# A change to a kernel

A Trainium2 kernel in Tile for eight cores. Each change is traced through the code before it is run; then its result is given, and at the end why.

## The inputs

From the reference program:

~~~python
kernel_name = 'mk_seq_preln_d1_jaxref_r8_90a8a0'
~~~

The reference program's inputs, by name, type and shape, before any split over the cores:

~~~text
L0_attn_hidden_states: bfloat16 [4, 512, 512]
L0_attn_Wq: bfloat16 [4096, 512]
L0_attn_Wk: bfloat16 [1024, 512]
L0_attn_Wv: bfloat16 [1024, 512]
L0_attn_Wo: bfloat16 [512, 4096]
L0_attn_Wg: bfloat16 [4096, 512]
L0_attn_Win: bfloat16 [32, 512]
L0_attn_dt_bias: bfloat16 [32]
L0_attn_A_log_bias: bfloat16 [32]
L0_attn_gnorm_w: bfloat16 [128]
L0_ffn_W: bfloat16 [512, 512]
L0_ffn_b: bfloat16 [512]
L0_ffn_Wq: bfloat16 [256, 512]
L0_ffn_Wk: bfloat16 [256, 512]
L0_ffn_A: bfloat16 [8, 16, 512]
L0_ffn_Bm: bfloat16 [8, 512, 16]
~~~

## The kernel

This version passes the check below.

~~~python
import numpy as np
import concourse.bass as bass
from concourse import mybir
from contextlib import ExitStack
F32 = mybir.dt.float32
BF = mybir.dt.bfloat16
FH = mybir.dt.float16
AF = mybir.ActivationFunctionType
OP = mybir.AluOpType
AX = mybir.AxisListType
GROUPS = [list(range(8))]
RANK = ("core_a", "core_b", "hbm")
NLE = "natural_log_exp_and_others"
def input_shard_spec():
    return {
        "L0_attn_hidden_states": (None, RANK, None),
        "L0_attn_Wq": (RANK, None),
        "L0_attn_Wk": (RANK, None),
        "L0_attn_Wv": (RANK, None),
        "L0_attn_Wg": (RANK, None),
        "L0_attn_Wo": (None, RANK),
        "L0_attn_Win": (RANK, None),
        "L0_attn_dt_bias": (RANK,),
        "L0_attn_A_log_bias": (RANK,),
        "L0_ffn_W": (RANK, None),
        "L0_ffn_Wq": (RANK, None),
        "L0_ffn_Wk": (RANK, None),
        "L0_ffn_A": (RANK, None, None),
        "L0_ffn_Bm": (RANK, None, None),
    }
def _bf16(a):
    import ml_dtypes
    return np.ascontiguousarray(a).astype(ml_dtypes.bfloat16)
def _tables():
    l = np.arange(512, dtype=np.float32)
    inv = (1.0 / 10000.0 ** (np.arange(0, 128, 2, dtype=np.float32) / 128)).astype(np.float32)
    ang = (inv[:, None] * l[None, :]).astype(np.float32)
    cos = np.concatenate([np.cos(ang), np.cos(ang)], 0)
    sin = np.concatenate([-np.sin(ang), np.sin(ang)], 0)
    rope = np.stack([cos, sin], 1).astype(np.float16)
    eye = np.eye(128, dtype=np.float32)
    one = np.ones((128, 128), np.float32)
    tri = np.triu(one)
    low = np.tril(one, -1)
    f32 = np.stack([eye, tri, low, one, -tri], 1)
    bft = _bf16(np.concatenate([eye, one / 128], 1))
    k = np.arange(64)
    j = np.arange(128)
    dl = np.ones((80, 256), np.float16)
    dl[:64, :128] = np.minimum(j, 64)[None, :] == k[:, None] + 1
    dl[:64, 128:] = j[None, :] - 64 == k[:, None]
    dr = np.zeros((80, 4, 128), np.float16)
    dr[:64, :, :64] = np.where(k[:, None] + 1 > k[None, :], -60000.0, 0.0)[:, None, :]
    dr[:64, :, 64:] = np.where(k[:, None] > k[None, :], -60000.0, 0.0)[:, None, :]
    for s in range(2):
        for h in range(4):
            dr[72 + s * 4 + h, h] = 1.0
    dtab = np.concatenate([dl, dr.reshape(80, 512)], 1)
    return rope, f32, bft, eye.astype(np.float16), dtab
def kernel(tc, ins, outs):
    nc = tc.nc
    ins = {k: v[tuple(slice(None) for _ in v.shape)] for k, v in ins.items()}
    E_ = mybir.EngineType
    with tc.manual_schedule(engines={E_.PE, E_.Activation, E_.DVE, E_.SP, E_.Pool}):
        _body(tc, nc, ins, outs[0])
def _body(tc, nc, ins, out):
    x = ins["L0_attn_hidden_states"]
    rope_np, f32_np, bft_np, eyeh_np, dt_np = _tables()
    rope_d = nc.inline_tensor(rope_np, name="ropetab")
    f_d = nc.inline_tensor(f32_np, name="f32tab")
    b_d = nc.inline_tensor(bft_np, name="bftab")
    h_d = nc.inline_tensor(eyeh_np, name="eyeh")
    d_d = nc.inline_tensor(dt_np, name="decaytab")
    def act(o, i, f, **kw):
        return nc.scalar.activation(out=o, in_=i, func=f, **kw)
    tt = nc.vector.tensor_tensor
    mm = nc.tensor.matmul
    NG = dict(skip_group_check=True)
    with ExitStack() as es:
        const = es.enter_context(tc.sbuf_pool(name="const", bufs=1))
        big = es.enter_context(tc.sbuf_pool(name="big", bufs=1))
        work = es.enter_context(tc.sbuf_pool(name="work", bufs=2))
        dram = es.enter_context(tc.tile_pool(name="dram", bufs=1, space=bass.MemoryType.DRAM))
        ps = es.enter_context(tc.psum_pool(name="ps", bufs=1))
        BANKS = {"A": 4, "py": 2, "pm": 2}
        def psum(tag, shape, dt=F32, name="pt"):
            return ps.tile(shape, dt, name=name, tag=tag, bufs=BANKS[tag])
        esA = ExitStack()
        pa = esA.enter_context(tc.sbuf_pool(name="phaseA", bufs=1))
        nc.scalar.preload_act_table_set(NLE)
        xo = [big.tile([128, 512], BF, name=f"xo{p}") for p in range(2)]
        for p in range(2):
            nc.sync.dma_start(out=xo[p][:], in_=x[2 * p : 2 * p + 2].rearrange("b q c -> (b q) c"))
        eyeh = const.tile([128, 128], FH, name="eyeh")
        nc.scalar.dma_start(out=eyeh[:], in_=h_d[:])
        ct = const.tile([128, 256], BF, name="ct")
        nc.sync.dma_start(out=ct[:], in_=b_d[:])
        ident = ct[:, 0:128]
        ones_m = ct[:, 128:256]
        wraw = big.tile([128, 16, 512], BF, name="wraw", tag="E")
        wq, wg, wkv = wraw[:, 0:4, :], wraw[:, 4:8, :], wraw[:, 12:14, :]
        win = pa.tile([4, 512], BF, name="win")
        nc.sync.dma_start(out=wkv[:, 0, :], in_=ins["L0_attn_Wk"])
        nc.sync.dma_start(out=wkv[:, 1, :], in_=ins["L0_attn_Wv"])
        nc.sync.dma_start(out=win[:], in_=ins["L0_attn_Win"])
        nc.sync.dma_start(out=wq, in_=ins["L0_attn_Wq"].rearrange("(t p) c -> p t c", p=128))
        cs = const.tile([128, 2, 512], FH, name="cs")
        nc.sync.dma_start(out=cs[:], in_=rope_d[:])
        sm = const.tile([128, 8], BF, name="sm")
        nc.gpsimd.dma_start(out=sm[:, 0:4], in_=ins["L0_attn_dt_bias"].unsqueeze(0).to_broadcast([128, 4]))
        nc.gpsimd.dma_start(out=sm[:, 4:8], in_=ins["L0_attn_A_log_bias"].unsqueeze(0).to_broadcast([128, 4]))
        gnb = const.tile([128, 1], BF, name="gnb")
        nc.gpsimd.dma_start(out=gnb[:], in_=ins["L0_attn_gnorm_w"].unsqueeze(1))
        ft = const.tile([128, 5, 128], F32, name="ft")
        LW = pa.tile([80, 16, 256], FH, name="LW")
        BD = pa.tile([80, 16, 512], FH, name="BD")
        fa = pa.tile([16, 512], BF, name="fa")
        fb = pa.tile([128, 4, 16], BF, name="fb")
        bias = const.tile([128, 512], BF, name="bias")
        def late_loads():
            q = nc.gpsimd
            wraw2 = pa.tile([128, 8, 512], BF, name="wraw2", tag="xv")
            wo, fl = wraw2[:, 0:4, :], wraw2[:, 4, :]
            q.dma_start(out=wo, in_=ins["L0_attn_Wo"].rearrange("(t p) c -> p t c", p=128))
            q.dma_start(out=fl[0:64], in_=ins["L0_ffn_W"])
            q.dma_start(out=fl[64:96], in_=ins["L0_ffn_Wq"])
            q.dma_start(out=fl[96:128], in_=ins["L0_ffn_Wk"])
            q.dma_start(out=fa[:], in_=ins["L0_ffn_A"].rearrange("e r c -> (e r) c"))
            q.dma_start(out=fb[:], in_=ins["L0_ffn_Bm"].rearrange("e (t p) r -> p (e t) r", p=128))
            q.dma_start(out=bias[:], in_=ins["L0_ffn_b"].unsqueeze(0).to_broadcast([128, 512]))
            return wo, fl
        eps = const.tile([128, 1], F32, name="eps")
        nc.vector.memset(eps[:], 1e-5)
        one1 = const.tile([128, 1], F32, name="one1")
        nc.vector.memset(one1[:], 1.0)
        def ln_stats(src):
            st = work.tile([128, 6], F32, name="st")
            mv = work.tile([128, 2], F32, name="mv")
            nc.vector.bn_stats(out=st[:], in_=src)
            nc.vector.bn_aggr(out=mv[:], in_=st[:])
            lv = work.tile([128, 1], F32, name="lv")
            act(lv[:], mv[:, 1:2], AF.Ln, bias=eps[:, 0:1])
            rs = work.tile([128, 1], F32, name="rs")
            act(rs[:], lv[:], AF.Exp, scale=-0.5)
            return mv, rs
        def ln_apply(src, dst, mv, rs):
            nc.vector.tensor_scalar(
                out=dst, in0=src, scalar1=mv[:, 0:1], scalar2=rs[:, 0:1], op0=OP.subtract, op1=OP.mult
            )
        xnT = [big.tile([128, 8, 512], FH, name=f"xnT{p}", tag=f"xnT{p}") for p in range(2)]
        lns = [ln_stats(xo[p][:]) for p in range(2)]
        snds = []
        for p in range(2):
            xn = work.tile([128, 512], FH, name="xn")
            ln_apply(xo[p][:], xn[:], *lns[p])
            pt = psum("A", [128, 4, 128], FH, name="pxt")
            for kt in range(4):
                nc.tensor.transpose(out=pt[:, kt, :], in_=xn[:, kt * 128 : kt * 128 + 128], identity=eyeh[:])
            snd = work.tile([128, 512], FH, name="snd")
            nc.vector.tensor_copy(out=snd[:], in_=pt[:].rearrange("p a b -> p (a b)"))
            snds.append(snd)
        def bcasts(items):
            with tc.collective(
                replica_groups=GROUPS, shared_outs=[d for d, _, _ in items], sems=len(items)
            ) as cc:
                incs = [
                    cc.remote_dma_broadcast_einops(d, s_, remote_sem=sem, repeat=pat)
                    for (d, s_, pat), sem in zip(items, cc.sems)
                ]
                for (d, _, _), sem, inc in zip(items, cc.sems, incs):
                    cc.wait_inc(sem, inc, acquire=[d])
        bcasts([(xnT[p][:], snds[p][:], "R p f -> S p R f") for p in range(2)])
        nc.gpsimd.dma_start(out=ft[:], in_=f_d[:])
        nc.gpsimd.dma_start(out=LW[:], in_=d_d[:, 0:256].unsqueeze(1).to_broadcast([80, 16, 256]))
        nc.gpsimd.dma_start(out=BD[:], in_=d_d[:, 256:768].unsqueeze(1).to_broadcast([80, 16, 512]))
        nc.gpsimd.dma_start(out=wg, in_=ins["L0_attn_Wg"].rearrange("(t p) c -> p t c", p=128))
        def xT(b, kt):
            o = kt * 128 + (b % 2) * 64
            return xnT[b // 2][:, :, o : o + 64]
        wqT = big.tile([128, 4, 512], BF, name="wqT")
        wgT = big.tile([128, 4, 512], BF, name="wgT")
        wkT = big.tile([128, 4, 128], BF, name="wkT")
        wvT = big.tile([128, 4, 132], BF, name="wvT")
        woT = big.tile([128, 4, 512], BF, name="woT")
        gnw = const.tile([128, 1], F32, name="gnw")
        def tr4(srcs, n=128, rows=128):
            p = psum("A", [n, 4, rows], BF, name="pw")
            for j, s in enumerate(srcs):
                nc.tensor.transpose(out=p[:, j, :], in_=s, identity=ct[0:rows, 0:rows])
            return p
        def kts(s):
            return [s[:, kt * 128 : kt * 128 + 128] for kt in range(4)]
        nc.vector.tensor_copy(out=wkT[:], in_=tr4(kts(wkv[:, 0, :]))[:])
        nc.vector.tensor_copy(out=wvT[:, :, 0:128], in_=tr4(kts(wkv[:, 1, :]))[:])
        nc.vector.tensor_copy(out=wvT[:, :, 128:132], in_=tr4(kts(win[:]), rows=4)[:])
        for kt in range(4):
            p = tr4([wq[:, t, kt * 128 : kt * 128 + 128] for t in range(4)])
            d = wqT[:, kt, :].rearrange("p (a b) -> p a b", a=4)
            if kt % 2:
                nc.vector.tensor_copy(out=d, in_=p[:])
            else:
                nc.scalar.copy(out=d, in_=p[:])
        nc.vector.tensor_copy(out=gnw[:], in_=gnb[:])
        def wg_tr(kt):
            p = tr4([wg[:, t, kt * 128 : kt * 128 + 128] for t in range(4)])
            nc.scalar.copy(out=wgT[:, kt, :].rearrange("p (a b) -> p a b", a=4), in_=p[:])
        def wo_tr(h):
            p = tr4([wo[:, t, h * 128 : h * 128 + 128] for t in range(4)])
            act(woT[:, h, :].rearrange("p (a b) -> p a b", a=4), p[:], AF.Copy, scale=gnw[:, 0:1])
        fs = pa.tile([128, 4, 144], BF, name="fs")
        fbs = pa.tile([16, 512], BF, name="fbs")
        fwT = big.tile([128, 8, 576], BF, name="fwT")
        bmT = big.tile([128, 512], BF, name="bmT")
        def ffn_tr():
            nc.scalar.copy(out=fs[:, :, 0:128], in_=tr4(kts(fl))[:])
            nc.scalar.copy(out=fs[:, :, 128:144], in_=tr4(kts(fa[:]), rows=16)[:])
            nc.scalar.copy(
                out=fbs[:], in_=tr4([fb[:, t, :] for t in range(4)], n=16)[:].rearrange("p a b -> p (a b)")
            )
        qT = big.tile([128, 4, 4, 512], FH, name="qT")
        kT = big.tile([128, 4, 512], FH, name="kT")
        vsb = big.tile([128, 16, 128], BF, name="vsb")
        ktok = big.tile([128, 16, 128], FH, name="ktok")
        dz = const.tile([128, 16, 4], F32, name="dz")
        def mm4(p, lts, b):
            for kt in range(4):
                mm(p, lhsT=lts(kt), rhs=xT(b, kt), start=kt == 0, stop=kt == 3)
        def swap(raw, n):
            swp = pa.tile([128, 4, 512], FH, name="swp", bufs=2)
            nc.sync.dma_start(out=swp[0:64, 0:n], in_=raw[64:128, 0:n])
            nc.sync.dma_start(out=swp[64:128, 0:n], in_=raw[0:64, 0:n])
            return swp
        def rope(dst, raw, swp, n):
            tt(out=dst, in0=raw[:, 0:n], in1=cs[:, 0:1, :].to_broadcast([128, n, 512]), op=OP.mult)
            yield
            tt(out=swp[:, 0:n], in0=swp[:, 0:n], in1=cs[:, 1:2, :].to_broadcast([128, n, 512]), op=OP.mult)
            tt(out=dst, in0=dst, in1=swp[:, 0:n], op=OP.add)
            yield
        def k_proj(pr, raw):
            for b in (2 * pr, 2 * pr + 1):
                p = psum("A", [128, 512], name="pk")
                mm4(p[:], lambda kt: wkT[:, kt, :], b)
                nc.scalar.copy(out=raw[:, b % 2, :], in_=p[:])
        def v_proj(b, xvf):
            for t2 in range(2):
                p = psum("A", [128, 2, 132], name="pv")
                for u in range(2):
                    t = 2 * t2 + u
                    for kt in range(4):
                        mm(
                            p[:, u, :], lhsT=xvf[:, 2 * kt + b % 2, 128 * t : 128 * t + 128], rhs=wvT[:, kt, :],
                            start=kt == 0, stop=kt == 3,
                        )
                c = 4 * b + 2 * t2
                nc.vector.tensor_copy(out=dz[:, c : c + 2, :], in_=p[:, :, 128:132])
                nc.scalar.copy(out=vsb[:, c : c + 2, :], in_=p[:, :, 0:128])
        def k_tok(b):
            p = psum("A", [128, 4, 128], FH, name="pkt")
            for t in range(4):
                nc.tensor.transpose(out=p[:, t, :], in_=kT[:, b, t * 128 : t * 128 + 128], identity=eyeh[:])
            nc.vector.tensor_copy(out=ktok[:, 4 * b : 4 * b + 4, :], in_=p[:])
        ea = const.tile([128, 4], F32, name="ea")
        act(ea[:], sm[:, 4:8], AF.Exp)
        kropes = []
        for pr in range(2):
            raw = pa.tile([128, 4, 512], FH, name="raw", bufs=2)
            xv = pa.tile([128, 8, 8, 64], FH, name="xv")
            xsrc = xnT[pr][:].rearrange("p r (k b q) -> p k b r q", b=2, q=64)
            xdst = xv[:].rearrange("p (k b) r q -> p k b r q", b=2)
            for b2 in range(2):
                nc.vector.tensor_copy(out=xdst[:, :, b2], in_=xsrc[:, :, b2])
            k_proj(pr, raw)
            swp = swap(raw, 2)
            r = rope(kT[:, 2 * pr : 2 * pr + 2, :], raw, swp, 2)
            xvf = xv[:].rearrange("p m r q -> p m (r q)")
            for b in (2 * pr, 2 * pr + 1):
                v_proj(b, xvf)
            next(r)
            kropes.append(r)
        raws = {}
        def q_proj(b, hs):
            if b not in raws:
                raws[b] = pa.tile([128, 4, 512], FH, name="raw", bufs=2)
            for h in hs:
                p = psum("A", [128, 512], name="pq")
                mm4(p[:], lambda kt: wqT[:, kt, h * 128 : h * 128 + 128], b)
                nc.scalar.copy(out=raws[b][:, h, :], in_=p[:])
        gsd = dram.tile([2, 16, 4, 3, 128], FH, name="gsd")
        egd = dram.tile([16, 4, 128], FH, name="egd")
        eG = big.tile([128, 16, 512], FH, name="eG")
        wdec = const.tile([128, 16, 4], F32, name="wdec")
        dec = const.tile([128, 16, 4], F32, name="dec")
        def c64(name):
            return pa.tile([128, 16, 4], F32, name=name)
        def decays():
            z = c64("z")
            tt(out=z[:], in0=dz[:], in1=sm[:, 0:4].unsqueeze(1).to_broadcast([128, 16, 4]), op=OP.add)
            az = c64("az")
            nc.vector.scalar_tensor_tensor(out=az[:], in0=z[:], scalar=-1.0, in1=z[:], op0=OP.mult, op1=OP.min)
            ez = c64("ez")
            act(ez[:], az[:], AF.Exp)
            lz = c64("lz")
            act(lz[:], ez[:], AF.Ln, bias=one1[:, 0:1])
            yield
            dt = c64("dt")
            nc.vector.scalar_tensor_tensor(out=dt[:], in0=z[:], scalar=0.0, in1=lz[:], op0=OP.max, op1=OP.add)
            dtc = c64("dtc")
            nc.vector.tensor_scalar_max(out=dtc[:], in0=dt[:], scalar1=1e-19)
            l3 = pa.tile([128, 2, 64], F32, name="l3")
            act(l3[:], dtc[:].rearrange("p a b -> p (a b)").unsqueeze(1).to_broadcast([128, 2, 64]), AF.Ln)
            g = c64("g")
            nc.vector.scalar_tensor_tensor(
                out=g[:], in0=dt[:], scalar=-1.0, in1=ea[:].unsqueeze(1).to_broadcast([128, 16, 4]),
                op0=OP.mult, op1=OP.mult,
            )
            g3 = pa.tile([128, 2, 64], F32, name="g3")
            nc.vector.tensor_scalar_max(
                out=g3[:], in0=g[:].rearrange("p a b -> p (a b)").unsqueeze(1).to_broadcast([128, 2, 64]), scalar1=-200.0
            )
            yield
            g3f = g3[:].rearrange("p a b -> p (a b)")
            l3f = l3[:].rearrange("p a b -> p (a b)")
            pg = psum("pm", [128, 4, 128], name="pgt")
            pt = pg[:, 3, :].rearrange("p (w a b) -> p w a b", w=2, b=4)
            mm(pg[:, 0, :], lhsT=g3f, rhs=ft[:, 1, :], start=True, stop=True, **NG)
            mm(pg[:, 1, :], lhsT=g3f, rhs=ft[:, 4, :], start=False, stop=False, **NG)
            mm(pg[:, 1, :], lhsT=l3f, rhs=ft[:, 0, :], start=False, stop=True, **NG)
            mm(pg[:, 3, 0:64], lhsT=ft[:, 2, :], rhs=g3[:, 0, :], start=False, stop=True, **NG)
            mm(pg[:, 3, 64:128], lhsT=ft[:, 3, :], rhs=g3[:, 0, :], start=False, stop=True, **NG)
            gs = pa.tile([128, 3, 128], FH, name="gs")
            nc.vector.tensor_copy(out=gs[:, 0:2], in_=pg[:, 0:2, :])
            tt(out=gs[64:128, 0:2], in0=pg[64:128, 0:2, :], in1=gs[64:128, 0:2], op=OP.subtract)
            wd = c64("wd")
            tt(out=wd[:], in0=l3[:, 0, :].rearrange("p (a b) -> p a b", b=4), in1=pt[:, 0], op=OP.add)
            nc.vector.tensor_copy(out=gs[:, 2], in_=gs[:, 1])
            eg = pa.tile([64, 128], FH, name="eg")
            act(eg[:], pg[0:64, 0, :], AF.Exp)
            act(dec[:], pt[:, 1], AF.Exp)
            act(wdec[:], wd[:], AF.Exp)
            nc.sync.dma_start(
                out=gsd[:].rearrange("s c h w i -> (s c h) (w i)"), in_=gs[:].rearrange("p w i -> p (w i)")
            )
            nc.sync.dma_start(out=egd[:].rearrange("c h i -> (c h) i"), in_=eg[:])
            yield
        def decay_loads():
            for s in range(2):
                r = 72 + s * 4
                nc.sync.dma_start(
                    out=LW[r : r + 4], in_=gsd[s, :, :, 1:3, :].rearrange("c h w i -> h c (w i)")
                )
            for h in range(4):
                nc.sync.dma_start(
                    out=BD[64 + 2 * h : 66 + 2 * h, :, h * 128 : h * 128 + 128], in_=gsd[:, :, h, 0, :]
                )
        def load_eG(pr):
            nc.sync.dma_start(
                out=eG[:, 8 * pr : 8 * pr + 8, :].rearrange("p c f -> p (c f)"),
                in_=egd[8 * pr : 8 * pr + 8].rearrange("c h i -> (c h i)").unsqueeze(0).to_broadcast([128, 4096]),
            )
        S = big.tile([128, 4, 3, 512], BF, name="S")
        xss = {}
        def xs_scale(b):
            for n in range(3):
                c = 4 * b + n
                xs = pa.tile([128, 4, 128], BF, name="xs", bufs=4)
                for h in range(4):
                    eng = nc.vector if h < 2 else nc.gpsimd
                    eng.tensor_scalar_mul(out=xs[:, h, :], in0=vsb[:, c, :], scalar1=wdec[:, c, h : h + 1])
                xss[c] = xs
        def states(b, n):
            c = 4 * b + n
            pc = psum("pm", [128, 4, 128], name="pc")
            mm(pc[:], lhsT=ktok[:, c, :], rhs=xss.pop(c)[:], start=True, stop=True)
            if n == 0:
                nc.scalar.copy(out=S[:, b, 0, :], in_=pc[:].rearrange("p a b -> p (a b)"))
            else:
                for h in range(4):
                    hs = slice(h * 128, h * 128 + 128)
                    nc.vector.scalar_tensor_tensor(
                        out=S[:, b, n, hs], in0=S[:, b, n - 1, hs], scalar=dec[:, c, h : h + 1],
                        in1=pc[:, h, :], op0=OP.mult, op1=OP.add,
                    )
        wo, fl = late_loads()
        chain = decays()
        next(chain)
        q_proj(0, range(0, 2))
        next(chain)
        next(kropes[0])
        next(kropes[1])
        q_proj(0, range(2, 4))
        next(chain)
        swp0 = swap(raws[0], 4)
        k_tok(0)
        k_tok(1)
        q_proj(1, range(0, 2))
        xs_scale(0)
        decay_loads()
        r0 = rope(qT[:, 0], raws[0], swp0, 4)
        next(r0)
        k_tok(2)
        k_tok(3)
        q_proj(1, range(2, 4))
        swp1 = swap(raws[1], 4)
        load_eG(0)
        next(r0)
        E = big.tile([128, 16, 4, 128], BF, name="E", tag="E")
        def decay(c):
            pd = psum("A", [128, 4, 128], name="pd")
            for a in range(2):
                sl = slice(64 * a, 64 * a + 64)
                mm(
                    pd[:, :, sl], lhsT=LW[:, c, 128 * a : 128 * a + 128],
                    rhs=BD[:, c, :].rearrange("p (h i) -> p h i", h=4)[:, :, sl], start=True, stop=True, **NG,
                )
            act(E[:, c], pd[:], AF.Exp)
        for n in range(4):
            q_proj(2, [n])
            if n < 2:
                wg_tr(2 * n)
                wg_tr(2 * n + 1)
            if n < 3:
                states(0, n)
            if n >= 2:
                for m in range(3):
                    decay(3 * (n - 2) + m)
        swp2 = swap(raws[2], 4)
        load_eG(1)
        r1 = rope(qT[:, 1], raws[1], swp1, 4)
        next(r1)
        next(r1)
        xs_scale(1)
        for n in range(4):
            q_proj(3, [n])
            for m in range(3):
                if 6 + 3 * n + m < 16:
                    decay(6 + 3 * n + m)
            if n >= 1:
                states(1, n - 1)
        swp3 = swap(raws[3], 4)
        r2 = rope(qT[:, 2], raws[2], swp2, 4)
        next(r2)
        next(r2)
        xs_scale(2)
        r3 = rope(qT[:, 3], raws[3], swp3, 4)
        gate = big.tile([128, 4, 4, 512], BF, name="gate")
        def scores(c):
            b, tk = c // 4, slice(c % 4 * 128, c % 4 * 128 + 128)
            psc = psum("pm", [128, 4, 128], name="psc")
            mm(psc[:], lhsT=kT[:, b, tk], rhs=qT[:, b, :, tk], start=True, stop=True)
            tt(out=E[:, c], in0=psc[:], in1=E[:, c], op=OP.mult)
            if c % 4:
                e = eG[:, c, :].rearrange("p (h i) -> p h i", h=4)
                nc.gpsimd.tensor_tensor(out=e, in0=qT[:, b, :, tk], in1=e, op=OP.mult)
        def gate_unit(u):
            b, h = u // 4, u % 4
            p = psum("A", [128, 512], name="pg")
            mm4(p[:], lambda kt: wgT[:, kt, h * 128 : h * 128 + 128], b)
            act(gate[:, b, h, :], p[:], AF.Silu)
            scores(u)
        def chunk_a(c):
            b, n = c // 4, c % 4
            py = psum("py", [128, 4, 128], name="py")
            mm(py[:], lhsT=vsb[:, c, :], rhs=E[:, c], start=True, stop=True, **NG)
            if n > 0:
                for h in range(4):
                    hs = slice(h * 128, h * 128 + 128)
                    mm(py[:, h, :], lhsT=S[:, b, n - 1, hs], rhs=eG[:, c, hs], start=False, stop=True, **NG)
            act(E[:, c], py[:], AF.Square)
            g = gate[:, b, :, n * 128 : n * 128 + 128]
            tt(out=g, in0=py[:], in1=g, op=OP.mult)
        rss, y2s, parts = {}, {}, {}
        def rstd(b):
            nc.scalar.preload_act_table_set(NLE)
            ms = psum("pm", [128, 16], name="ms")
            for n in range(4):
                for h in range(4):
                    m = 4 * n + h
                    mm(ms[:, m : m + 1], lhsT=E[:, 4 * b + n, h, :], rhs=ones_m[:, 0:1], start=True, stop=True, **NG)
            lr = work.tile([128, 16], F32, name="lr")
            act(lr[:], ms[:], AF.Ln, bias=eps[:, 0:1])
            rss[b] = work.tile([128, 16], BF, name="rss")
            act(rss[b][:], lr[:], AF.Exp, scale=-0.5)
        def chunk_c(c):
            b, n = c // 4, c % 4
            if n == 0:
                y2s[b] = pb.tile([128, 4, 4, 128], BF, name="y2")
            pr_ = psum("pm", [128, 4, 128], name="prr")
            for h in range(4):
                m = 4 * n + h
                mm(
                    pr_[:, h, :], lhsT=rss[b][:, m : m + 1].to_broadcast([128, 128]), rhs=ident,
                    start=True, stop=True, **NG,
                )
            g = gate[:, b, :, n * 128 : n * 128 + 128]
            y2 = y2s[b]
            for a in range(2):
                w16 = slice(16 * (2 * n + a), 16 * (2 * n + a) + 16)
                tt(
                    out=y2[:, :, :, w16],
                    in0=g[:, :, 64 * a : 64 * a + 64].rearrange("p h (t u) -> p h t u", u=16),
                    in1=pr_[:, :, 64 * a : 64 * a + 64].rearrange("p h (t u) -> p h t u", u=16),
                    op=OP.mult,
                )
        def wo_piece(b, t):
            if t == 0:
                parts[b] = pb.tile([128, 4, 512], BF, name="part")
            po = psum("A", [128, 512], name="po")
            for h in range(4):
                mm(po[:], lhsT=y2s[b][:, h, t, :], rhs=woT[:, h, :], start=h == 0, stop=h == 3)
            nc.scalar.copy(out=parts[b][:, t, :], in_=po[:])
        alls = [big.tile([128, 8, 512], BF, name=f"alls{p}", tag=f"xnT{p}") for p in range(2)]
        red = [big.tile([128, 512], BF, name=f"red{p}") for p in range(2)]
        def reduce_batch(b, part):
            dst = red[b // 2][64 * (b % 2) : 64 * (b % 2) + 64, :]
            with tc.collective(replica_groups=GROUPS, shared_outs=[dst], shared_ins=[part[:]], sems=1) as cc:
                (s,) = cc.sems
                inc = cc.remote_dma_broadcast_einops(
                    dst, part[:], remote_sem=s, reduce="R (S p) t c -> S (t p) c", op=OP.add
                )
                cc.wait_inc(s, inc, acquire=[dst], acquire_for_writing=[part[:]])
        yos = {}
        def ffn(pr):
            x2 = pb.tile([128, 512], F32, name="x2", bufs=1)
            tt(out=x2[:], in0=xo[pr][:], in1=red[pr][:], op=OP.add)
            mv, rs = ln_stats(x2[:])
            yield
            xn = pb.tile([128, 512], FH, name="xnf", bufs=1)
            ln_apply(x2[:], xn[:], mv, rs)
            pt_ = psum("A", [128, 4, 128], FH, name="pft")
            for kt in range(4):
                nc.tensor.transpose(out=pt_[:, kt, :], in_=xn[:, kt * 128 : kt * 128 + 128], identity=eyeh[:])
            xT_ = pb.tile([128, 4, 128], FH, name="xTf", bufs=1)
            nc.vector.tensor_copy(out=xT_[:], in_=pt_[:])
            tt(out=x2[:], in0=x2[:], in1=bias[:], op=OP.add)
            yield
            pqk = psum("A", [128, 8, 64], name="pqk")
            ph = psum("A", [128, 8, 16], name="ph")
            pw_ = psum("A", [128, 512], name="pwf")
            for kt in range(4):
                o = kt * 144
                mm(pqk[:], lhsT=xT_[:, kt, :], rhs=fwT[:, :, o + 64 : o + 128], start=kt == 0, stop=kt == 3)
            for kt in range(4):
                o = kt * 144
                mm(ph[:], lhsT=xT_[:, kt, :], rhs=fwT[:, :, o + 128 : o + 144], start=kt == 0, stop=kt == 3)
            for kt in range(4):
                o = kt * 144
                mm(pw_[:], lhsT=xT_[:, kt, :], rhs=fwT[:, :, o : o + 64], start=kt == 0, stop=False)
            ksb = pb.tile([128, 8, 32], F32, name="ksb", bufs=1)
            act(ksb[:], pqk[:, :, 32:64], AF.Copy)
            pr_ = pb.tile([128, 8, 32], F32, name="prod", bufs=1)
            tt(out=pr_[:], in0=pqk[:, :, 0:32], in1=ksb[:], op=OP.mult)
            sc = work.tile([128, 8], F32, name="scf")
            nc.vector.tensor_reduce(out=sc[:], in_=pr_[:], axis=AX.X, op=OP.add)
            mx = work.tile([128, 1], F32, name="mx")
            nc.vector.tensor_reduce(out=mx[:], in_=sc[:], axis=AX.X, op=OP.max)
            sc2 = work.tile([128, 8], F32, name="sc2")
            nc.vector.tensor_scalar(out=sc2[:], in0=sc[:], scalar1=mx[:, 0:1], scalar2=None, op0=OP.subtract)
            ex = work.tile([128, 8], F32, name="ex")
            sm_ = work.tile([128, 1], F32, name="smx")
            act(ex[:], sc2[:], AF.Exp, scale=float(1.0 / np.sqrt(32.0)), accum_out=sm_[:])
            yield
            rv = work.tile([128, 1], F32, name="rv")
            nc.vector.reciprocal(out=rv[:], in_=sm_[:])
            hw = pb.tile([128, 8, 16], BF, name="hw", bufs=1)
            nc.vector.scalar_tensor_tensor(
                out=hw[:], in0=ph[:], scalar=rv[:, 0:1], in1=ex[:].unsqueeze(2).to_broadcast([128, 8, 16]),
                op0=OP.mult, op1=OP.mult,
            )
            pht = psum("A", [128, 128], BF, name="pht")
            nc.tensor.transpose(out=pht[:], in_=hw[:].rearrange("p a b -> p (a b)"), identity=ident)
            hT = pb.tile([128, 128], BF, name="hT", bufs=1)
            nc.vector.tensor_copy(out=hT[:], in_=pht[:])
            yield
            mm(pw_[:], lhsT=hT[:], rhs=bmT[:], start=False, stop=True)
            yo = pb.tile([128, 512], BF, name="yo", bufs=1)
            tt(out=yo[:], in0=pw_[:], in1=x2[:], op=OP.add)
            yos[pr] = yo
            yield
        def gather(pr):
            bcasts([(alls[pr][:], yos[pr][:], "R q c -> S q R c")])
            for b2 in range(2):
                nc.sync.dma_start(
                    out=out[2 * pr + b2].rearrange("(r q) c -> q r c", q=64),
                    in_=alls[pr][64 * b2 : 64 * b2 + 64, :, :],
                )
        f0 = ffn(0)
        for u in range(28):
            if u < 16:
                gate_unit(u)
            if 4 <= u < 20:
                chunk_a(u - 4)
            if u < 2:
                next(r3)
            if u == 1:
                ffn_tr()
            if u == 2:
                xs_scale(3)
            if u < 3:
                states(2, u)
            elif 4 <= u < 7:
                states(3, u - 4)
            if 3 <= u < 7:
                wo_tr(u - 3)
            if u == 7:
                bcasts(
                    [
                        (fwT[:], fs[:].rearrange("p a b -> p (a b)"), "R p f -> S p R f"),
                        (bmT[:], fbs[:], "R p f -> S (R p) f"),
                    ]
                )
                esA.close()
                pb = es.enter_context(tc.sbuf_pool(name="phaseB", bufs=2, reuse_waits="tile"))
            if u in (7, 11, 15, 19):
                rstd(u // 4 - 1)
                if u < 15:
                    nc.scalar.preload_act_table_set("silu_and_others")
            if 8 <= u < 24:
                chunk_c(u - 8)
            if 12 <= u:
                wo_piece((u - 12) // 4, u % 4)
                if u % 4 == 3:
                    reduce_batch((u - 12) // 4, parts[(u - 12) // 4])
        for _ in f0:
            pass
        gather(0)
        for _ in ffn(1):
            pass
        gather(1)
~~~

## The check

Each version is built for the chip and then run in the instruction-level simulator with its race detector on. The run must end, and the outputs must be finite and agree with the reference within bounds. A version can fail by a data race, a semaphore race, a deadlock, NaN or inf, wrong values, a read of memory that it has not written, or a refusal by the build. The simulator fills memory that was never written with NaN and refuses most reads of bytes that still belong to an earlier tile. Tile gives a tile its slot at its first write; tiles of one tag take their slots in the order in which the code first writes them, while other ready work may be reordered; a deadlock over slots is found when the kernel is built.

## Change 1, to the kernel above

~~~diff
--- before.py
+++ after.py
@@ -147,18 +147,19 @@
             nc.vector.tensor_scalar(
                 out=dst, in0=src, scalar1=mv[:, 0:1], scalar2=rs[:, 0:1], op0=OP.subtract, op1=OP.mult
             )
-        xnT = [big.tile([128, 8, 512], FH, name=f"xnT{p}", tag=f"xnT{p}") for p in range(2)]
+        xb = [big.tile([128, 8, 256], FH, name=f"xb{b}") for b in range(4)]
         lns = [ln_stats(xo[p][:]) for p in range(2)]
         snds = []
-        for p in range(2):
+        def send_prep(p):
             xn = work.tile([128, 512], FH, name="xn")
             ln_apply(xo[p][:], xn[:], *lns[p])
             pt = psum("A", [128, 4, 128], FH, name="pxt")
             for kt in range(4):
                 nc.tensor.transpose(out=pt[:, kt, :], in_=xn[:, kt * 128 : kt * 128 + 128], identity=eyeh[:])
-            snd = work.tile([128, 512], FH, name="snd")
-            nc.vector.tensor_copy(out=snd[:], in_=pt[:].rearrange("p a b -> p (a b)"))
-            snds.append(snd)
+            for b2 in range(2):
+                snd = work.tile([128, 4, 64], FH, name="snd", bufs=4)
+                nc.vector.tensor_copy(out=snd[:], in_=pt[:, :, 64 * b2 : 64 * b2 + 64])
+                snds.append(snd)
         def bcasts(items):
             with tc.collective(
                 replica_groups=GROUPS, shared_outs=[d for d, _, _ in items], sems=len(items)
@@ -169,14 +170,15 @@
                 ]
                 for (d, _, _), sem, inc in zip(items, cc.sems, incs):
                     cc.wait_inc(sem, inc, acquire=[d])
-        bcasts([(xnT[p][:], snds[p][:], "R p f -> S p R f") for p in range(2)])
+        send_prep(0)
+        send_prep(1)
+        bcasts([(xb[b][:], snds[b][:].rearrange("p k q -> p (k q)"), "R p f -> S p R f") for b in range(4)])
         nc.gpsimd.dma_start(out=ft[:], in_=f_d[:])
         nc.gpsimd.dma_start(out=LW[:], in_=d_d[:, 0:256].unsqueeze(1).to_broadcast([80, 16, 256]))
         nc.gpsimd.dma_start(out=BD[:], in_=d_d[:, 256:768].unsqueeze(1).to_broadcast([80, 16, 512]))
         nc.gpsimd.dma_start(out=wg, in_=ins["L0_attn_Wg"].rearrange("(t p) c -> p t c", p=128))
         def xT(b, kt):
-            o = kt * 128 + (b % 2) * 64
-            return xnT[b // 2][:, :, o : o + 64]
+            return xb[b][:, :, kt * 64 : kt * 64 + 64]
         wqT = big.tile([128, 4, 512], BF, name="wqT")
         wgT = big.tile([128, 4, 512], BF, name="wgT")
         wkT = big.tile([128, 4, 128], BF, name="wkT")
@@ -193,7 +195,7 @@
         nc.vector.tensor_copy(out=wkT[:], in_=tr4(kts(wkv[:, 0, :]))[:])
         nc.vector.tensor_copy(out=wvT[:, :, 0:128], in_=tr4(kts(wkv[:, 1, :]))[:])
         nc.vector.tensor_copy(out=wvT[:, :, 128:132], in_=tr4(kts(win[:]), rows=4)[:])
-        for kt in range(4):
+        def wq_tr(kt):
             p = tr4([wq[:, t, kt * 128 : kt * 128 + 128] for t in range(4)])
             d = wqT[:, kt, :].rearrange("p (a b) -> p a b", a=4)
             if kt % 2:
@@ -236,11 +238,10 @@
             tt(out=swp[:, 0:n], in0=swp[:, 0:n], in1=cs[:, 1:2, :].to_broadcast([128, n, 512]), op=OP.mult)
             tt(out=dst, in0=dst, in1=swp[:, 0:n], op=OP.add)
             yield
-        def k_proj(pr, raw):
-            for b in (2 * pr, 2 * pr + 1):
-                p = psum("A", [128, 512], name="pk")
-                mm4(p[:], lambda kt: wkT[:, kt, :], b)
-                nc.scalar.copy(out=raw[:, b % 2, :], in_=p[:])
+        def k_proj(b, raw):
+            p = psum("A", [128, 512], name="pk")
+            mm4(p[:], lambda kt: wkT[:, kt, :], b)
+            nc.scalar.copy(out=raw[:, b % 2, :], in_=p[:])
         def v_proj(b, xvf):
             for t2 in range(2):
                 p = psum("A", [128, 2, 132], name="pv")
@@ -248,7 +249,7 @@
                     t = 2 * t2 + u
                     for kt in range(4):
                         mm(
-                            p[:, u, :], lhsT=xvf[:, 2 * kt + b % 2, 128 * t : 128 * t + 128], rhs=wvT[:, kt, :],
+                            p[:, u, :], lhsT=xvf[:, kt, 128 * t : 128 * t + 128], rhs=wvT[:, kt, :],
                             start=kt == 0, stop=kt == 3,
                         )
                 c = 4 * b + 2 * t2
@@ -264,17 +265,17 @@
         kropes = []
         for pr in range(2):
             raw = pa.tile([128, 4, 512], FH, name="raw", bufs=2)
-            xv = pa.tile([128, 8, 8, 64], FH, name="xv")
-            xsrc = xnT[pr][:].rearrange("p r (k b q) -> p k b r q", b=2, q=64)
-            xdst = xv[:].rearrange("p (k b) r q -> p k b r q", b=2)
-            for b2 in range(2):
-                nc.vector.tensor_copy(out=xdst[:, :, b2], in_=xsrc[:, :, b2])
-            k_proj(pr, raw)
+            xvw = pa.tile([128, 2, 4, 512], FH, name="xv")
+            for b in (2 * pr, 2 * pr + 1):
+                nc.vector.tensor_copy(
+                    out=xvw[:, b % 2].rearrange("p k (r q) -> p k r q", q=64),
+                    in_=xb[b][:].rearrange("p r (k q) -> p k r q", q=64),
+                )
+                k_proj(b, raw)
+                v_proj(b, xvw[:, b % 2])
+                wq_tr(b)
             swp = swap(raw, 2)
             r = rope(kT[:, 2 * pr : 2 * pr + 2, :], raw, swp, 2)
-            xvf = xv[:].rearrange("p m r q -> p m (r q)")
-            for b in (2 * pr, 2 * pr + 1):
-                v_proj(b, xvf)
             next(r)
             kropes.append(r)
         raws = {}
@@ -287,7 +288,7 @@
                 nc.scalar.copy(out=raws[b][:, h, :], in_=p[:])
         gsd = dram.tile([2, 16, 4, 3, 128], FH, name="gsd")
         egd = dram.tile([16, 4, 128], FH, name="egd")
-        eG = big.tile([128, 16, 512], FH, name="eG")
+        eG = big.tile([128, 16, 512], FH, name="eG", tag="eG")
         wdec = const.tile([128, 16, 4], F32, name="wdec")
         dec = const.tile([128, 16, 4], F32, name="dec")
         def c64(name):
@@ -429,17 +430,18 @@
         next(r1)
         next(r1)
         xs_scale(1)
+        r2 = rope(qT[:, 2], raws[2], swp2, 4)
+        next(r2)
         for n in range(4):
             q_proj(3, [n])
             for m in range(3):
                 if 6 + 3 * n + m < 16:
                     decay(6 + 3 * n + m)
+            if n == 1:
+                next(r2)
             if n >= 1:
                 states(1, n - 1)
         swp3 = swap(raws[3], 4)
-        r2 = rope(qT[:, 2], raws[2], swp2, 4)
-        next(r2)
-        next(r2)
         xs_scale(2)
         r3 = rope(qT[:, 3], raws[3], swp3, 4)
         gate = big.tile([128, 4, 4, 512], BF, name="gate")
@@ -502,16 +504,20 @@
                     op=OP.mult,
                 )
         def wo_piece(b, t):
-            if t == 0:
-                parts[b] = pb.tile([128, 4, 512], BF, name="part")
+            nt = 2 if b == 3 else 4
+            if t % nt == 0:
+                parts[b] = pb.tile([128, nt, 512], BF, name="part", tag=f"part{nt}")
             po = psum("A", [128, 512], name="po")
             for h in range(4):
                 mm(po[:], lhsT=y2s[b][:, h, t, :], rhs=woT[:, h, :], start=h == 0, stop=h == 3)
-            nc.scalar.copy(out=parts[b][:, t, :], in_=po[:])
-        alls = [big.tile([128, 8, 512], BF, name=f"alls{p}", tag=f"xnT{p}") for p in range(2)]
+            nc.scalar.copy(out=parts[b][:, t % nt, :], in_=po[:])
+            if t % nt == nt - 1:
+                reduce_rows(b, parts[b], t + 1 - nt)
+        alls = []
         red = [big.tile([128, 512], BF, name=f"red{p}") for p in range(2)]
-        def reduce_batch(b, part):
-            dst = red[b // 2][64 * (b % 2) : 64 * (b % 2) + 64, :]
+        def reduce_rows(b, part, t0):
+            r0 = 64 * (b % 2) + 16 * t0
+            dst = red[b // 2][r0 : r0 + 16 * part.shape[1], :]
             with tc.collective(replica_groups=GROUPS, shared_outs=[dst], shared_ins=[part[:]], sems=1) as cc:
                 (s,) = cc.sems
                 inc = cc.remote_dma_broadcast_einops(
@@ -520,16 +526,16 @@
                 cc.wait_inc(s, inc, acquire=[dst], acquire_for_writing=[part[:]])
         yos = {}
         def ffn(pr):
-            x2 = pb.tile([128, 512], F32, name="x2", bufs=1)
+            x2 = pb.tile([128, 512], F32, name="x2", bufs=2)
             tt(out=x2[:], in0=xo[pr][:], in1=red[pr][:], op=OP.add)
             mv, rs = ln_stats(x2[:])
             yield
-            xn = pb.tile([128, 512], FH, name="xnf", bufs=1)
+            xn = pb.tile([128, 512], FH, name="xnf", bufs=2)
             ln_apply(x2[:], xn[:], mv, rs)
             pt_ = psum("A", [128, 4, 128], FH, name="pft")
             for kt in range(4):
                 nc.tensor.transpose(out=pt_[:, kt, :], in_=xn[:, kt * 128 : kt * 128 + 128], identity=eyeh[:])
-            xT_ = pb.tile([128, 4, 128], FH, name="xTf", bufs=1)
+            xT_ = pb.tile([128, 4, 128], FH, name="xTf", bufs=2)
             nc.vector.tensor_copy(out=xT_[:], in_=pt_[:])
             tt(out=x2[:], in0=x2[:], in1=bias[:], op=OP.add)
             yield
@@ -545,9 +551,9 @@
             for kt in range(4):
                 o = kt * 144
                 mm(pw_[:], lhsT=xT_[:, kt, :], rhs=fwT[:, :, o : o + 64], start=kt == 0, stop=False)
-            ksb = pb.tile([128, 8, 32], F32, name="ksb", bufs=1)
+            ksb = pb.tile([128, 8, 32], F32, name="ksb", bufs=2)
             act(ksb[:], pqk[:, :, 32:64], AF.Copy)
-            pr_ = pb.tile([128, 8, 32], F32, name="prod", bufs=1)
+            pr_ = pb.tile([128, 8, 32], F32, name="prod", bufs=2)
             tt(out=pr_[:], in0=pqk[:, :, 0:32], in1=ksb[:], op=OP.mult)
             sc = work.tile([128, 8], F32, name="scf")
             nc.vector.tensor_reduce(out=sc[:], in_=pr_[:], axis=AX.X, op=OP.add)
@@ -561,44 +567,51 @@
             yield
             rv = work.tile([128, 1], F32, name="rv")
             nc.vector.reciprocal(out=rv[:], in_=sm_[:])
-            hw = pb.tile([128, 8, 16], BF, name="hw", bufs=1)
+            hw = pb.tile([128, 8, 16], BF, name="hw", bufs=2)
             nc.vector.scalar_tensor_tensor(
                 out=hw[:], in0=ph[:], scalar=rv[:, 0:1], in1=ex[:].unsqueeze(2).to_broadcast([128, 8, 16]),
                 op0=OP.mult, op1=OP.mult,
             )
             pht = psum("A", [128, 128], BF, name="pht")
             nc.tensor.transpose(out=pht[:], in_=hw[:].rearrange("p a b -> p (a b)"), identity=ident)
-            hT = pb.tile([128, 128], BF, name="hT", bufs=1)
+            hT = pb.tile([128, 128], BF, name="hT", bufs=2)
             nc.vector.tensor_copy(out=hT[:], in_=pht[:])
             yield
             mm(pw_[:], lhsT=hT[:], rhs=bmT[:], start=False, stop=True)
-            yo = pb.tile([128, 512], BF, name="yo", bufs=1)
+            yo = pb.tile([128, 512], BF, name="yo", bufs=2)
             tt(out=yo[:], in0=pw_[:], in1=x2[:], op=OP.add)
             yos[pr] = yo
             yield
         def gather(pr):
-            bcasts([(alls[pr][:], yos[pr][:], "R q c -> S q R c")])
+            al, yo = alls[0][:, pr], yos[pr]
+            if pr == 0:
+                bcasts([(al, yo[:], "R q c -> S q R c")])
+            else:
+                bcasts([(al[64 * a : 64 * a + 64], yo[64 * a : 64 * a + 64], "R q c -> S q R c") for a in range(2)])
             for b2 in range(2):
                 nc.sync.dma_start(
-                    out=out[2 * pr + b2].rearrange("(r q) c -> q r c", q=64),
-                    in_=alls[pr][64 * b2 : 64 * b2 + 64, :, :],
+                    out=out[2 * pr + b2].rearrange("(r q) c -> q r c", q=64), in_=al[64 * b2 : 64 * b2 + 64],
                 )
         f0 = ffn(0)
-        for u in range(28):
+        for u in range(29):
             if u < 16:
                 gate_unit(u)
+            if u in (8, 12, 16):
+                rstd(u // 4 - 2)
+                if u < 16:
+                    nc.scalar.preload_act_table_set("silu_and_others")
             if 4 <= u < 20:
                 chunk_a(u - 4)
-            if u < 2:
+            if u == 0 or u == 2:
                 next(r3)
             if u == 1:
                 ffn_tr()
-            if u == 2:
+            if 2 <= u < 5:
+                states(2, u - 2)
+            elif 6 <= u < 9:
+                states(3, u - 6)
+            if u == 5:
                 xs_scale(3)
-            if u < 3:
-                states(2, u)
-            elif 4 <= u < 7:
-                states(3, u - 4)
             if 3 <= u < 7:
                 wo_tr(u - 3)
             if u == 7:
@@ -608,21 +621,27 @@
                         (bmT[:], fbs[:], "R p f -> S (R p) f"),
                     ]
                 )
+            if u == 8:
                 esA.close()
                 pb = es.enter_context(tc.sbuf_pool(name="phaseB", bufs=2, reuse_waits="tile"))
-            if u in (7, 11, 15, 19):
-                rstd(u // 4 - 1)
-                if u < 15:
-                    nc.scalar.preload_act_table_set("silu_and_others")
-            if 8 <= u < 24:
-                chunk_c(u - 8)
-            if 12 <= u:
-                wo_piece((u - 12) // 4, u % 4)
-                if u % 4 == 3:
-                    reduce_batch((u - 12) // 4, parts[(u - 12) // 4])
-        for _ in f0:
-            pass
+            if 9 <= u < 21:
+                chunk_c(u - 9)
+            elif u in (21, 22):
+                chunk_c(2 * u - 30)
+                chunk_c(2 * u - 29)
+            if 13 <= u:
+                wo_piece((u - 13) // 4, (u - 13) % 4)
+            if u == 20:
+                rstd(3)
+                alls.append(big.tile([128, 2, 8, 512], BF, name="alls", tag="eG"))
+            if u == 27:
+                next(f0)
+        f1 = ffn(1)
+        for _ in range(3):
+            next(f0)
+        next(f1)
+        next(f0)
         gather(0)
-        for _ in ffn(1):
-            pass
+        for _ in range(4):
+            next(f1)
         gather(1)
~~~

### Trace

1. Hunks in order.
- `xnT` (two 8192-byte tiles) becomes `xb` (four 4096-byte tiles). `send_prep` cuts each `pxt` bank into two `snd` tiles, `bufs=4`.
- The first `bcasts` has four items and four semaphores. `xT` is reindexed.
- The `wq` transposes become `wq_tr(kt)`, called from the pr loop. `k_proj` takes one batch, and `v_proj` indexes `xvf[:, kt]`. `xvw` takes tag `xv`.
- `eG` gets tag `eG`. `r2` moves ahead of and into the `q_proj(3)` loop.
- `wo_piece` picks part tiles of 4 or 2 blocks (tags `part4`, `part2`) and calls `reduce_rows`.
- `alls` becomes one tile on tag `eG`. The ffn tiles get `bufs=2`. `gather(1)` sends two halves.
- The main loop runs to 29 with `rstd`, `states`, `xs_scale`, `esA.close`, `chunk_c` and `wo_piece` moved. `f0` and `f1` interleave.

2. Does the new shard layout carry the same values? `pt[:, :, 64*b2 : 64*b2+64]` gives [128,4,64], sent as f=256 with f = kt*64+q. `xb[b]` is [128,8,256], and `xT(b,kt)` takes columns kt*64..kt*64+63, giving [128,8,64], 512 columns in (r q) order. `snds` index order is p0b0, p0b1, p1b0, p1b1, which is b=0..3. Four `snd` tiles in four slots never wrap, and each is written before `bcasts`. The operands agree.

3. `xvw[:, b % 2]` is [128,4,512]. Its "p k (r q)" view receives "p r (k q) -> p k r q" from `xb[b]`. For t=3, `xvf[:, kt, 384:512]` covers r=6,7, the same tokens as before. Tile size is 2*4*512*2 = 8192 bytes, equal to `wraw2` on the same tag. `wraw2` is filled after `v_proj(3)` in code order, so its write can wait for those reads.

4. Is `wqT` complete before `q_proj(0)`? `wq_tr(b)` runs for b=0,1 in pr=0 and b=2,3 in pr=1, so kt 0..3 are all written. `q_proj(0, range(0, 2))` comes after `late_loads`. `wraw` yields its slot to `E` only at `decay`, later still. No unwritten read.

5. Do the rope moves clash over `raw` or `swp` (two slots each)? `raws[3]` takes the slot of `raws[1]`, whose swap and `r1` are issued before. `r2` reads `raws[2]` and `swp2`, both written after `q_proj(2)`; its second half sits at n=1. `swp3` takes the slot of `swp1`, finished by `r1`. No instruction in DVE order waits for a later one.

6. `xs` has four slots. `xs_scale(2)` makes c=8,9,10, popped by `states(2,0..2)` at u=2,3,4. `xs_scale(3)` at u=5 makes c=12,13,14, popped at u=6,7,8. `states(3,2)` at u=8 stands above `esA.close()`, so no phaseA tile is touched after closing. `r3` ends at u=2, `wo_tr` at u=6, and the `fs`/`fbs` broadcast is at u=7. `scores(12)` needs `qT[:,3]` only at u=12, and `chunk_a(9)` needs S[2] at u=13.

7. `rstd(0)` at u=8 reads the squares of chunks 0..3, written by `chunk_a` at u=4..7. `rstd(1)` at 12 needs 4..7 (u=8..11), `rstd(2)` at 16 needs 8..11 (u=12..15), and `rstd(3)` at 20 needs 12..15 (u=16..19). `chunk_c(0)` is at u=9 and `chunk_c(11)` at u=20. At u=21 the formulas 2u-30 and 2u-29 give 12,13, and at u=22 they give 14,15. `rss` slots: `rss[2]` at u=16 replaces `rss[0]`, last read at u=12; `rss[3]` at u=20 replaces `rss[1]`, last read at u=16. Activation tables: NLE is loaded for Ln/Exp and silu is reloaded at u=8 and 12, while the last Silu is at u=15. All match.

8. Does `y2` deadlock with two slots? `y2[2]` is first written at u=17, and `wo_piece(0,3)` is at u=16. `y2[3]` is first written at u=21, and `wo_piece(1,3)` is at u=20. Both releases precede. `pb` exists from u=8, before `chunk_c(0)` at 9.

9. Do the split reductions land on the right rows? For b<3, t=3: `t0 = 0`, 64 rows at 64*(b%2). For b=3, t=1: r0 = 64, rows 64..95; for t=3: t0=2, r0 = 96, rows 96..127. In `y2`, t is the 16-token block and w16 the rank block, so "(S p) t c -> S (t p) c" puts block t at 16t; with two blocks it yields 32 rows from 16*t0. `part2` has two slots for two tiles. `part4`'s third tile, at u=21, reuses the slot whose collective at u=16 has `acquire_for_writing`. The row arithmetic holds.

10. Is `alls` over `eG` safe? `eG` is 16*512*2 = 16384 bytes and `alls` is 2*8*512*2 = 16384. The last `eG` read is the PE matmul of `chunk_a(15)` at u=19, before the tile call at u=20 and long before the write in `gather(0)`. Peers write remotely, but `shared_outs` names the destination, the same arrangement by which the earlier tile replaced its predecessor. The two gathers use disjoint halves [:,0] and [:,1]; the second's partition halves 0..63 and 64..127 have their own semaphores, each awaited with its own destination. Output DMAs follow `wait_inc`.

11. The ffn generators yield five times. `f0`: one at u=27, three after the loop, then one more sets `yos[0]`. `f1`: one, then four, setting `yos[1]` before `gather(1)`. `f0` reads `red[0]`, whose reductions fall at u=16 and 20; `f1` reads `red[1]` after the u=24, 26 and 28 reductions. The stretch of `f1` between `f0`'s steps allocates no PSUM. In "A", pqk, ph, pw_ and pht fit four banks after pft frees. `st`, `mv`, `rs` have two slots, and f0's are used by `ln_apply` before f1 asks for its own.

12. Space: `xb` equals the old `xnT`, and the `snd` total is 4*512 = 2048, as before. phaseB grows by about 11.5 KiB to roughly 35 KiB, inside phaseA's freed region of about 60 KiB.

13. The forecast is a pass. The riskiest new access is the remote write into `alls` over `eG`, closed by the first write of `alls`, in `gather(0)`, which waits for the last `eG` read in `chunk_a(15)`, together with `shared_outs`. Remaining doubt rests on the builder's handling of four-semaphore collectives and 32-row reductions, whose internals are not printed.

Verdict before the run: it passes the check (chance of passing: 83 in 100).

### Result

The version passed the check.

## Why change 1 passed

A near version deadlocked:

~~~text
concourse.bass_interp.DeadlockException: Deadlock detected!
Tile x2_1516 (needed by I-1517, InstTensorTensor from kernel.py::530) is waiting for a slot of tag 'x2' (without tag= or offset=, a tile's tag is its name) of pool 'phaseB' (bufs=1); all of that tag's slots are held by x2_1450.
If the tiles on a line above must be live at the same time, raise bufs= for their tag or give some of them another tag.
Core 0, ins I-1520, InstBNStats from kernel.py::139 deadlocked waiting for instruction I-1517, InstTensorTensor from kernel.py::530 to complete in instruction I-1520
[cut]
~~~

From that version to this one (the hunks that bear on the fault; 3 others are left out):

~~~diff
--- before.py
+++ after.py
@@ -527,14 +527,14 @@
         yos = {}
         def ffn(pr):
-            x2 = pb.tile([128, 512], F32, name="x2", bufs=1)
+            x2 = pb.tile([128, 512], F32, name="x2", bufs=2)
             tt(out=x2[:], in0=xo[pr][:], in1=red[pr][:], op=OP.add)
             mv, rs = ln_stats(x2[:])
             yield
-            xn = pb.tile([128, 512], FH, name="xnf", bufs=1)
+            xn = pb.tile([128, 512], FH, name="xnf", bufs=2)
             ln_apply(x2[:], xn[:], mv, rs)
             pt_ = psum("A", [128, 4, 128], FH, name="pft")
             for kt in range(4):
                 nc.tensor.transpose(out=pt_[:, kt, :], in_=xn[:, kt * 128 : kt * 128 + 128], identity=eyeh[:])
-            xT_ = pb.tile([128, 4, 128], FH, name="xTf", bufs=1)
+            xT_ = pb.tile([128, 4, 128], FH, name="xTf", bufs=2)
             nc.vector.tensor_copy(out=xT_[:], in_=pt_[:])
             tt(out=x2[:], in0=x2[:], in1=bias[:], op=OP.add)
~~~

The place most easily broken is the new interleaving of the two ffn generators. After the loop, `f0` is stepped three more times, then `next(f1)` runs, then `next(f0)`. That first step of `f1` writes a new `x2` tile with `tt(out=x2[:], in0=xo[pr][:], in1=red[pr][:], op=OP.add)`. The last step of `f0`, `tt(out=yo[:], in0=pw_[:], in1=x2[:], op=OP.add)`, still has to read its own `x2`. Both are `nc.vector` instructions, and `tc.manual_schedule` lists the DVE engine, so the second stands behind the first.

With one slot, as in the near version, the earlier instruction waits for a slot that only the later one releases. The message says so: x2_1516, needed by I-1517, waits for tag 'x2' (bufs=1), held by x2_1450; I-1520 (the `bn_stats`) waits for I-1517. It names tile and holder but not the missing reader; in the printed code the `yo` add is the only read of `f0`'s `x2` still to come at that point.

`x2 = pb.tile([128, 512], F32, name="x2", bufs=2)` gives both tiles a slot. The passing kernel before the change had `bufs=1` safely because `for _ in f0` was exhausted before `ffn(1)` began. The rule, from the message and code: tiles live at once need a slot each.

The trace in hindsight. The nearest to the deciding one is step 11: it gets the generator order right (`f0` five yields, `f1` one step before the last of `f0`) but tests the slots of "`st`, `mv`, `rs`" and the PSUM banks, not `x2`, the tile live across the interleaving. Step 1 lists "`bufs=2`" for the ffn tiles without saying what needs it. Step 13 names `alls` over `eG` as the riskiest access, while the near version broke on `x2`. The recounted sums hold: 16384 bytes each for `alls` and `eG`, 11776 bytes growth of phaseB. The pass settles, for the simulator, the doubt about the four-item collective and 32-row reductions; no chip run is shown.

To carry over. When two generator calls that share tile tags are interleaved in a manual schedule, list each tile that is still to be read when the other call first writes the same tag, and check that the tag has a slot for both.
